# A change to a kernel

A Trainium2 kernel in raw Bass. Each change is traced through the code before it is run; then its result is given, and at the end why.

## The inputs

From the reference program:

~~~python
kernel_name = 'mk_cond_resid_d1_seqx_r2_8d1098'
_drawn_inputs = setup_inputs
def setup_inputs(seed: int=0):
    np.random.seed(seed)
    _w = jnp.asarray
    def _rec_inputs():
        import jax
        import jax.numpy as jnp
        _rk = jax.random.key(seed)
        x = -0.0003929 + 0.9999 * jax.random.normal(jax.random.fold_in(_rk, 1), (64, 128, 2048), jnp.float32)
        _lenS = 128 - jax.random.randint(jax.random.fold_in(_rk, 7), (64,), 0, max(1, 128 // 4) + 1, jnp.int32)
        _lenS2 = 128 - jax.random.randint(jax.random.fold_in(_rk, 8), (64,), 0, max(1, 128 // 4) + 1, jnp.int32)
        itok_B_8_3872 = jax.random.randint(jax.random.fold_in(_rk, 11), (64,), 8, 3873, jnp.int32)
        return (x, itok_B_8_3872)
    x, itok_B_8_3872 = _rec_inputs()
    def _L0_cond_setup():
        import math
        import jax, jax.numpy as jnp
        import numpy as np
        H, N, B, L = (128, 64, 16, 2048)
        DT_MIN, DT_MAX = (0.001, 0.1)
        def _get_kernel(log_dt, C, log_A_real, A_imag, length):
            Cc = C[..., 0] + 1j * C[..., 1]
            dt = jnp.exp(log_dt)
            A = -jnp.exp(log_A_real) + 1j * A_imag
            dtA = A * dt[:, None]
            P = dtA[:, :, None] * jnp.arange(length, dtype=jnp.float32)
            Cs = Cc * (jnp.exp(dtA) - 1.0) / A
            K = 2.0 * jnp.einsum('hn,hnl->hl', Cs, jnp.exp(P)).real
            return K
        key = jax.random.key(seed)
        ks = jax.random.split(key, 6)
        u = jax.random.normal(ks[0], (B, H, L), dtype=jnp.float32)
        length = jax.random.randint(ks[1], (B,), 0, L)
        log_dt = jax.random.uniform(ks[2], (H,), dtype=jnp.float32) * (math.log(DT_MAX) - math.log(DT_MIN)) + math.log(DT_MIN)
        C = jax.random.normal(ks[3], (H, N, 2), dtype=jnp.float32)
        log_A_real = jnp.log(0.5 * jnp.ones((H, N), dtype=jnp.float32))
        A_imag = math.pi * jnp.broadcast_to(jnp.arange(N, dtype=jnp.float32), (H, N))
        D = jax.random.normal(ks[4], (H,), dtype=jnp.float32)
        return {'u': u, 'length': length, 'log_dt': log_dt, 'C': C, 'log_A_real': log_A_real, 'A_imag': A_imag, 'D': D}
    _L0_cond_all = _L0_cond_setup()
    _L0_cond_in = {k: v for k, v in _L0_cond_all.items() if k in ('log_dt', 'C', 'log_A_real', 'A_imag', 'D')}
    del _L0_cond_all
    return {'x': x, 'itok_B_8_3872': itok_B_8_3872, 'L0_cond_log_dt': _L0_cond_in['log_dt'], 'L0_cond_C': _L0_cond_in['C'], 'L0_cond_log_A_real': _L0_cond_in['log_A_real'], 'L0_cond_A_imag': _L0_cond_in['A_imag'], 'L0_cond_D': _L0_cond_in['D']}
def setup_inputs(seed=0):
    import zlib
    import numpy as np
    out = dict(_drawn_inputs(seed))
    spreads = {'L0_cond_log_A_real': (-0.6931471824645996, 0.2)}
    factors = {}
    for name, (base, spread) in spreads.items():
        noise = np.random.default_rng([zlib.crc32(name.encode()), seed]).standard_normal(out[name].shape)
        drawn = base * np.exp(spread * noise) if base else spread * noise
        out[name] = jnp.asarray(drawn.astype(out[name].dtype))
    for name, factor in factors.items():
        out[name] = (out[name] * factor).astype(out[name].dtype)
    return out
~~~

## The kernel

This version passes the check below. Lines that stand in the diff are not repeated here, as marked.

~~~python
import math
from contextlib import ExitStack
import concourse.bass as bass
from concourse import mybir
ALU = mybir.AluOpType
ACT = mybir.ActivationFunctionType
F32 = mybir.dt.float32
F32R = mybir.dt.float32r
I32 = mybir.dt.int32
B, H, L, N = 64, 128, 2048, 64
P = 128
BLK = 128
CHUNK = 2 * BLK
HALF = L // 2
# ... lines 15 to 21 stand in the diff
POWERS = [2 ** k for k in range(11)]
NPOW = len(POWERS)
ZCOLS = [(1, 7), (2, 6), (3, 5), (5, 8)]
HOPS = [(1, 7, 1), (1, 6, 2), (0, 4, 4)]
S_X1, S_X2, S_Y1, S_Y2, S_R = 16, 17, 18, 19, 20
NSPEC = 26
def s4d_kernel(nc, x, length, log_dt, C, log_A_real, A_imag, D, out):
    ctx = ExitStack()
    with ctx:
        def sb(name, shape, dt=F32):
            return ctx.enter_context(nc.sbuf_tensor(name, shape, dt))
        def sem(name):
            return ctx.enter_context(nc.semaphore(name))
        krows = nc.dram_tensor("krows", [H, KROW], F32)
        prm = sb("prm", [P, 1 + N])
        cin = sb("cin", [P, 2 * N])
        aim = sb("aim", [P, N])
        drow = sb("drow", [1, H])
        ilen = sb("ilen", [P, 1], I32)
        flen = sb("flen", [P, 1])
        ex0 = sb("ex0", [P, 1 + N])
        wide = sb("wide", [P, 3 * NPOW * N])
        em1 = sb("em1", [P, N])
        cs = sb("cs", [P, 8, N])
        nat = sb("nat", [P, NSPEC, P])
        spec = sb("spec", [P, NSPEC, H])
        ident = sb("ident", [P, P])
# ... lines 49 to 56 stand in the diff
        q4 = sb("q4", [P, H * 8])
        RV = sb("RV", [P, H, 12])
        bsel = sb("bsel", [P, H, SQ])
        onei = sb("onei", [1, 8, SQ])
# ... lines 61 to 74 stand in the diff
        pf = [sb(f"pf{i}", [P, 2, CHUNK]) for i in range(2)]
        fhi = [sb(f"fhi{i}", [P, CHUNK], F32R) for i in range(2)]
        flo = [sb(f"flo{i}", [P, CHUNK], F32R) for i in range(2)]
        traw = [sb(f"traw{i}", [P, CHUNK]) for i in range(2)]
        thi = [sb(f"thi{i}", [P, CHUNK], F32R) for i in range(2)]
        tlo = [sb(f"tlo{i}", [P, CHUNK], F32R) for i in range(2)]
        npn = NPOW * N
# ... lines 82 to 88 stand in the diff
        ti = wide[:, 2 * npn:3 * npn].bitcast(I32)
        dexp = wide[0:1, 0:H * SQ].rearrange("p (h i) -> p h i", i=SQ)
        ksb = nat[:, 0:SQ, :]
        def bank(name):
            return ctx.enter_context(nc.psum_tensor(name, [P, 512], F32))
        xt = [bank("xt_even"), bank("xt_odd")]
        vb = bank("vb")
        tab = bank("tab")
        yb = [[bank(f"y{i}{k}") for k in range(2)] for i in range(2)]
        pro = [xt[0], xt[1], vb, tab, yb[0][0], yb[0][1], yb[1][0]]
        s_prm = sem("s_prm")
        s_len = sem("s_len")
        s_pool0 = sem("s_pool0")
        s_dve = sem("s_dve")
# ... lines 103 to 112 stand in the diff
        s_gpa = sem("s_gpa")
        s_kz = sem("s_kz")
        s_kd = sem("s_kd")
        s_x = [sem(f"s_x{i}") for i in range(SLOTS)]
        s_out = [sem(f"s_out{i}") for i in range(SLOTS)]
        s_t = [sem(f"s_t{i}") for i in range(2)]
        s_tr = sem("s_tr")
        s_et = sem("s_et")
        s_in = sem("s_in")
# ... lines 122 to 130 stand in the diff
        s_elo = sem("s_elo")
        s_fhi = sem("s_fhi")
        s_flo = sem("s_flo")
        s_thi = sem("s_thi")
        s_tlo = sem("s_tlo")
        s_pred = sem("s_pred")
        s_pf = sem("s_pf")
        s_r = sem("s_r")
        x_v = x.rearrange("b h (m f t) -> h f b m t", f=2, t=CHUNK)
        o_v = out.rearrange("b h (m f t) -> h f b m t", f=2, t=CHUNK)
        def groups(eng, body):
            for j in range(SLOTS):
                body(0, j)
# ... lines 144 to 168 stand in the diff
                link(eng.tensor_tensor(b, t2[:, part, :, old], s, ALU.mult))
                link(eng.tensor_tensor(t1[:, part, :, new], a, b, ALU.subtract))
                eng.tensor_tensor(a, t2[:, part, :, old], c, ALU.mult)
                link(eng.tensor_tensor(b, t1[:, part, :, old], s, ALU.mult))
                link(eng.tensor_tensor(t2[:, part, :, new], a, b, ALU.add))
                m *= 2
        block = ctx.enter_context(nc.Block())
        @block.sync
        def _(sp):
            sp.dma_start(prm[:, 0:1], log_dt.rearrange("(h a) -> h a", a=1)).then_inc(s_prm, 16)
            sp.dma_start(prm[:, 1:1 + N], log_A_real).then_inc(s_prm, 16)
            sp.dma_start(cin[:], C.rearrange("h n c -> h (n c)")).then_inc(s_prm, 16)
            sp.dma_start(aim[:], A_imag).then_inc(s_prm, 16)
            sp.dma_start(drow[:], D.rearrange("(a h) -> a h", a=1)).then_inc(s_prm, 16)
            for f in range(2):
# ... lines 184 to 198 stand in the diff
            sp.wait_ge(s_ksb, 4)
            for c in range(8):
                dst = bass.AP(krows.ap().tensor, c * KROW, [[SQ, SQ], [8 * KROW, SQ], [1, SQ]])
                sp.dma_start(dst, ksb[c * SQ:(c + 1) * SQ, :, c * SQ:(c + 1) * SQ]).then_inc(s_kd, 16)
            sp.wait_ge(s_kz, 16)
# ... lines 204 to 227 stand in the diff
            def link(ins):
                done[0] += 1
                ins.then_inc(s_gp, 1)
                pool.wait_ge(s_gp, done[0])
            link(pool.memset(zpad[:], 0.0))
            link(pool.memset(ident[:], 0.0))
            link(pool.affine_select(out=ident[:], in_=ident[:], compare_op=ALU.not_equal, fill=1.0, base=0,
                                    pattern=[[-1, P]], channel_multiplier=1))
            link(pool.tensor_tensor(dmask[:], ident[:, 0:N], ident[:, N:2 * N], ALU.add))
            link(pool.memset(onei[:], 0.0))
# ... lines 238 to 329 stand in the diff
            def link(ins):
                done[0] += 1
                ins.then_inc(s_dve, 1)
                dve.wait_ge(s_dve, done[0])
            LOG2E = 1.0 / math.log(2.0)
            LN2A = 0.693359375
            LN2B = math.log(2.0) - LN2A
            ROUND = 1.5 * 2.0 ** 23
            def exp(dst, src, n, minus1=None):
                k, r, q, i = ta[:, 0:n], tb[:, 0:n], tc_[:, 0:n], ti[:, 0:n]
                link(dve.tensor_scalar(r, src, -87.0, 87.0, ALU.max, ALU.min))
                link(dve.tensor_scalar(k, r, LOG2E, ROUND, ALU.mult, ALU.add))
                link(dve.tensor_scalar(k, k, ROUND, None, ALU.subtract))
                link(dve.scalar_tensor_tensor(out=r, in0=k, scalar=-LN2A, in1=r, op0=ALU.mult, op1=ALU.add))
                link(dve.scalar_tensor_tensor(out=r, in0=k, scalar=-LN2B, in1=r, op0=ALU.mult, op1=ALU.add))
                dve.tensor_scalar(i, k, 127.0, float(2 ** 23), ALU.add, ALU.mult)
                link(dve.tensor_scalar(q, r, 1.0 / math.factorial(7), None, ALU.mult))
                for d in range(6, 0, -1):
                    link(dve.scalar_tensor_tensor(out=q, in0=q, scalar=1.0 / math.factorial(d), in1=r,
                                                  op0=ALU.add, op1=ALU.mult))
                two_k = i.bitcast(F32)
                link(dve.scalar_tensor_tensor(out=dst, in0=q, scalar=1.0, in1=two_k, op0=ALU.add, op1=ALU.mult))
                if minus1 is not None:
                    m = minus1.shape[1]
                    link(dve.tensor_tensor(q[:, 0:m], q[:, 0:m], two_k[:, 0:m], ALU.mult))
                    link(dve.scalar_tensor_tensor(out=minus1, in0=two_k[:, 0:m], scalar=-1.0, in1=q[:, 0:m],
                                                  op0=ALU.add, op1=ALU.add))
            dve.wait_ge(s_prm, 16 * 5)
            exp(ex0[:], prm[:], 1 + N)
            dt = ex0[:, 0:1]
            link(dve.tensor_scalar(arg[:, 0, :], ex0[:, 1:1 + N], dt, -1.0, ALU.mult, ALU.mult))
            link(dve.tensor_scalar(ang[:, 0, :], aim[:], dt, None, ALU.mult))
            for k in range(1, NPOW):
                dve.tensor_scalar(arg[:, k, :], arg[:, 0, :], float(POWERS[k]), None, ALU.mult)
                ins = dve.tensor_scalar(ang[:, k, :], ang[:, 0, :], float(POWERS[k]), None, ALU.mult)
            link(ins)
            c1 = 6.28125
            c2 = round((2 * math.pi - c1) * 2 ** 21) / 2 ** 21
            c3 = 2 * math.pi - c1 - c2
            flat = ang.rearrange("p k n -> p (k n)")
            link(dve.tensor_scalar(ta, flat, 1.0 / (2 * math.pi), ROUND, ALU.mult, ALU.add))
            link(dve.tensor_scalar(ta, ta, ROUND, None, ALU.subtract))
            for c in (c1, c2, c3):
                link(dve.scalar_tensor_tensor(out=flat, in0=ta, scalar=-c, in1=flat, op0=ALU.mult, op1=ALU.add))
            link(dve.tensor_scalar(flat, flat, 3.1415925, -3.1415925, ALU.min, ALU.max))
            dve.tensor_copy(cs[:, 0, 0:1], ex0[:, 0:1]).then_inc(s_ang, 1)
            exp(mag.rearrange("p k n -> p (k n)"), arg.rearrange("p k n -> p (k n)"), NPOW * N, em1[:])
            dve.wait_ge(s_sin, 1)
            m, s, f = (t.rearrange("p k n -> p (k n)") for t in (mag, sh, sn))
# ... lines 379 to 385 stand in the diff
            l1i = lim[:, 0, :]
            dve.tensor_tensor(dn, ar, ar, ALU.mult)
            link(dve.tensor_tensor(t1, ai, ai, ALU.mult))
            link(dve.tensor_tensor(dn, dn, t1, ALU.add))
            link(dve.reciprocal(dn, dn))
            dve.tensor_tensor(n1, l1i, ai, ALU.mult)
            link(dve.tensor_tensor(t1, l1r, ar, ALU.mult))
            link(dve.tensor_tensor(n1, n1, t1, ALU.subtract))
            dve.tensor_tensor(n2, l1r, ai, ALU.mult)
            link(dve.tensor_tensor(t1, l1i, ar, ALU.mult))
            link(dve.scalar_tensor_tensor(out=n2, in0=n2, scalar=-1.0, in1=t1, op0=ALU.mult, op1=ALU.subtract))
            link(dve.tensor_tensor(n1, n1, dn, ALU.mult))
            link(dve.tensor_tensor(n2, n2, dn, ALU.mult))
            c_re = cin[:].rearrange("p (n c) -> p c n", c=2)[:, 0, :]
            c_im = cin[:].rearrange("p (n c) -> p c n", c=2)[:, 1, :]
            dve.tensor_tensor(cr, c_re, n1, ALU.mult)
            link(dve.tensor_tensor(t1, c_im, n2, ALU.mult))
            link(dve.tensor_tensor(cr, cr, t1, ALU.subtract))
            dve.tensor_tensor(ci, c_re, n2, ALU.mult)
            link(dve.tensor_tensor(t1, c_im, n1, ALU.mult))
            link(dve.tensor_tensor(ci, ci, t1, ALU.add))
# ... lines 407 to 415 stand in the diff
            put(S_X2, im, lre[:, 0, :], -1.0)
            put(S_Y1, re, cr, 2.0)
            put(S_Y1, im, ci, -2.0)
            put(S_Y2, re, ci, 2.0)
            put(S_Y2, im, cr, 2.0)
            for q in range(3):
                put(S_R + 2 * q, re, lre[:, 8 + q, :])
                put(S_R + 2 * q, im, lim[:, 8 + q, :], -1.0)
                put(S_R + 2 * q + 1, re, lim[:, 8 + q, :])
                ins = put(S_R + 2 * q + 1, im, lre[:, 8 + q, :])
            ins.then_inc(s_nat, 1)
            dve.wait_ge(s_len, 32)
            link(dve.tensor_copy(flen[:], ilen[:]))
            dve.wait_ge(s_pool0, 1)
            link(dve.tensor_scalar(mask[:], mask[:], flen[:, 0:1], None, ALU.is_lt))
            for k in range(2):
# ... lines 432 to 507 stand in the diff
                mm = pe.matmul(o, onei[:].rearrange("p c i -> p (c i)"),
# ... lines 509 to 587 stand in the diff
    import concourse.bacc as _bacc
    from concourse import mybir as _mybir
    from concourse.bass_utils import run_bass_kernel_spmd as _run
    nc = _bacc.Bacc("TRN2", target_bir_lowering=False, num_devices=1)
    arrays, args = {}, []
    for name in _INS:
        a = _np.ascontiguousarray(inputs[name])
        arrays[f"in_{name}_dram"] = a
        args.append(nc.dram_tensor(f"in_{name}_dram", a.shape, _mybir.dt.from_np(a.dtype), kind="ExternalInput").ap())
    out = nc.dram_tensor("out_0_dram", inputs["x"].shape, _mybir.dt.float32, kind="ExternalOutput").ap()
    s4d_kernel(nc, *args, out)
    r = _run(nc, [arrays], core_ids=[0])
    return r.results[0]["out_0_dram"]
~~~

## The check

Each version is built for the chip and then run in the instruction-level simulator with its race detector on. The run must end, and the outputs must be finite and agree with the reference within bounds. A version can fail by a data race, a semaphore race, a deadlock, NaN or inf, wrong values, a read of memory that it has not written, or a refusal by the build. The simulator fills memory that was never written with NaN and refuses most reads of bytes that still belong to an earlier tile.

## Change 1, to the kernel above

~~~diff
--- before.py
+++ after.py
@@ -15,7 +15,7 @@
 CPH = HALF // CHUNK
 NC = 2 * CPH
 SQ = 16
-SLOTS = 4
+SLOTS = 6
 GROUPS = H // SLOTS
 KROW = 384
 PAD = BLK - 1
@@ -49,8 +49,8 @@
         dmask = sb("dmask", [P, N])
         W1 = sb("W1", [P, 2, H, SQ])
         W2 = sb("W2", [P, 2, H, SQ])
-        B1 = sb("B1", [P, 2, H, SQ])
-        B2 = sb("B2", [P, 2, H, SQ])
+        B1 = sb("B1", [P, 1, H, SQ])
+        B2 = sb("B2", [P, 1, H, SQ])
         q1 = sb("q1", [P, H * 8])
         q2 = sb("q2", [P, H * 8])
         q3 = sb("q3", [P, H * 8])
@@ -61,14 +61,13 @@
         zpad = sb("zpad", [P, PAD + 2])
         mask = sb("mask", [P, HALF], I32)
         xs = [sb(f"xs{i}", [P, HALF]) for i in range(SLOTS)]
-        uhi = [sb(f"uhi{i}", [P, NC * B], F32R) for i in range(2)]
-        ulo = [sb(f"ulo{i}", [P, NC * B], F32R) for i in range(2)]
+        uhi = [[sb(f"uhi{i}{p}", [P, NC * B], F32R) for p in range(2)] for i in range(2)]
+        ulo = [[sb(f"ulo{i}{p}", [P, NC * B], F32R) for p in range(2)] for i in range(2)]
         uod = [sb(f"uod{i}", [P, NC * B]) for i in range(2)]
         zhi = [sb(f"zhi{i}", [P, NC * B], F32R) for i in range(2)]
         zlo = [sb(f"zlo{i}", [P, NC * B], F32R) for i in range(2)]
-        ehi = [sb(f"ehi{i}", [P, P], F32R) for i in range(2)]
-        elo = [sb(f"elo{i}", [P, P], F32R) for i in range(2)]
-        eod = [sb(f"eod{i}", [P, P]) for i in range(2)]
+        ehi = [sb(f"ehi{i}", [P, 2 * P], F32R) for i in range(2)]
+        elo = [sb(f"elo{i}", [P, 2 * P], F32R) for i in range(2)]
         rot = [sb(f"rot{i}", [P, 12, N], F32R) for i in range(2)]
         tw1 = sb("tw1", [P, 2, SQ, SQ])
         tw2 = sb("tw2", [P, 2, SQ, SQ])
@@ -82,7 +81,7 @@
         def view(t, a=0):
             return t[:, a:a + npn].rearrange("p (k n) -> p k n", n=N)
         ta, tb, tc_, arg = q1[:, 0:npn], q2[:, 0:npn], q3[:, 0:npn], view(q4)
-        mag, lre = view(xs[2]), view(xs[3])
+        mag, lre = view(xs[4]), view(xs[5])
         flatb = bsel[:].rearrange("p h i -> p (h i)")
         sn, sh = view(flatb), view(flatb, npn)
         ang, lim = view(wide), view(wide, npn)
@@ -103,10 +102,15 @@
         s_gp = sem("s_gp")
         s_ang = sem("s_ang")
         s_sin = sem("s_sin")
+        s_lam = sem("s_lam")
+        s_nata = sem("s_nata")
         s_nat = sem("s_nat")
         s_turn = sem("s_turn")
         s_spec = sem("s_spec")
         s_btab = sem("s_btab")
+        s_dexp = sem("s_dexp")
+        s_ytab = sem("s_ytab")
+        s_bsel = sem("s_bsel")
         s_tabs = sem("s_tabs")
         s_k = sem("s_k")
         s_ksb = sem("s_ksb")
@@ -122,9 +126,9 @@
         s_l = sem("s_l")
         s_intra = sem("s_intra")
         s_y = sem("s_y")
-        s_uhi = sem("s_uhi")
+        s_uhi = [sem(f"s_uhi{p}") for p in range(2)]
+        s_ulo = [sem(f"s_ulo{p}") for p in range(2)]
         s_uod = sem("s_uod")
-        s_ulo = sem("s_ulo")
         s_zhi = sem("s_zhi")
         s_zlo = sem("s_zlo")
         s_ehi = sem("s_ehi")
@@ -144,25 +148,21 @@
             with eng.Fori(1, GROUPS - 1) as g:
                 for j in range(SLOTS):
                     body(g, j)
-            for j in range(SLOTS):
-                body(GROUPS - 1, j)
-        def forward(t):
-            return t[:, 1, :].rearrange("p (i j) -> p i j", j=SQ)[:, ::-1, :]
-        def three_d(t):
-            return t[:].rearrange("p (i j) -> p i j", j=SQ)
+            for h in range((GROUPS - 1) * SLOTS, H):
+                body(h // SLOTS, h % SLOTS)
+        def on(g, j, d):
+            return g + (j + d) // SLOTS, (j + d) % SLOTS
         def chan(g, j):
             return g * SLOTS + j
-        def is_last(g, j, ahead=1):
-            return isinstance(g, int) and chan(g, j) + ahead >= H
-        def is_first(g, j, back=1):
-            return isinstance(g, int) and chan(g, j) < back
-        def double(eng, link, t1, t2, part, back, first, ua, ub):
+        def exists(g, j, d):
+            return not isinstance(g, int) or 0 <= chan(g, j) + d < H
+        def double(eng, link, t1, t2, part, first, ua, ub):
             m = 1
             for k in range(4):
                 c = spec[:, 2 * (first + k), :].unsqueeze(2).broadcast_to([P, H, m])
                 s = spec[:, 2 * (first + k) + 1, :].unsqueeze(2).broadcast_to([P, H, m])
-                old = slice(SQ - m, SQ) if back else slice(0, m)
-                new = slice(SQ - 2 * m, SQ - m) if back else slice(m, 2 * m)
+                old = slice(SQ - m, SQ)
+                new = slice(SQ - 2 * m, SQ - m)
                 a = ua[:, 0:H * m].rearrange("p (h m) -> p h m", m=m)
                 b = ub[:, 0:H * m].rearrange("p (h m) -> p h m", m=m)
                 eng.tensor_tensor(a, t1[:, part, :, old], c, ALU.mult)
@@ -184,15 +184,16 @@
                 sp.dma_start(ilen[f * B:(f + 1) * B, :], length.rearrange("(b a) -> b a", a=1)).then_inc(s_len, 16)
             def load_x(g, j):
                 for f in range(2):
-                    sp.dma_start(xs[j][f * B:(f + 1) * B, :].rearrange("p (m t) -> p m t", t=CHUNK), x_v[chan(g, j), f]).then_inc(s_x[j], 16)
-            def store(h, j):
+                    sp.dma_start(xs[j][f * B:(f + 1) * B, :].rearrange("p (m t) -> p m t", t=CHUNK),
+                                 x_v[chan(g, j), f]).then_inc(s_x[j], 16)
+            def store(g, j):
                 for f in range(2):
-                    sp.dma_start(o_v[h, f], xs[j][f * B:(f + 1) * B, :].rearrange("p (m t) -> p m t", t=CHUNK)).then_inc(s_out[j], 16)
+                    sp.dma_start(o_v[chan(g, j), f],
+                                 xs[j][f * B:(f + 1) * B, :].rearrange("p (m t) -> p m t", t=CHUNK)).then_inc(s_out[j], 16)
             def load_t(g, j):
-                row = krows.ap()
-                src = bass.AP(row.tensor, chan(g, j) * KROW, [[1, P], [1, CHUNK]])
+                src = bass.AP(krows.ap().tensor, chan(g, j) * KROW, [[1, P], [1, CHUNK]])
                 sp.dma_start(traw[j % 2][:], src).then_inc(s_t[j % 2], 16)
-            for j in range(2):
+            for j in range(3):
                 load_x(0, j)
             sp.wait_ge(s_pool0, 1)
             sp.dma_start(krows.ap()[:, CHUNK:CHUNK + PAD], zpad[:, 0:PAD]).then_inc(s_kz, 16)
@@ -204,24 +205,23 @@
             sp.wait_ge(s_kd, 16 * 8)
             for j in range(2):
                 load_t(0, j)
-            def channel(g, j):
+            def slot(g, j):
                 h = chan(g, j)
-                if not is_first(g, j):
-                    pj = (j - 1) % SLOTS
+                if exists(g, j, 3):
+                    if exists(g, j, -3):
+                        sp.wait_ge(s_out[(j + 3) % SLOTS], 32 * on(g, j, 3)[0])
+                    load_x(*on(g, j, 3))
+                if exists(g, j, 2):
+                    sp.wait_ge(s_intra, h + 1)
+                    load_t(*on(g, j, 2))
+                if exists(g, j, -1):
                     sp.wait_ge(s_pred, 2 * h)
-                    store(h - 1, pj)
-                if not is_last(g, j, 2):
-                    if not is_first(g, j, 2):
-                        k = (g if j >= 2 else g - 1)
-                        sp.wait_ge(s_out[(j + 2) % SLOTS], 32 * (k + 1))
-                    load_x(g + (j + 2) // SLOTS, (j + 2) % SLOTS)
-                    sp.wait_ge(s_intra, h + 1)
-                    load_t(g + (j + 2) // SLOTS, (j + 2) % SLOTS)
-            groups(sp, channel)
+                    store(*on(g, j, -1))
+            groups(sp, slot)
             sp.wait_ge(s_pred, 2 * H)
-            store(H - 1, SLOTS - 1)
+            store((H - 1) // SLOTS, (H - 1) % SLOTS)
             for j in range(SLOTS):
-                sp.wait_ge(s_out[j], 32 * GROUPS)
+                sp.wait_ge(s_out[j], 32 * len(range(j, H, SLOTS)))
         @block.gpsimd
         def _(pool):
             done = [0]
@@ -238,92 +238,109 @@
             link(pool.memset(onei[:, :, SQ - 1:SQ], 1.0))
             link(pool.iota(mask[0:B, :], pattern=[[2 * CHUNK, CPH], [1, CHUNK]], base=0, channel_multiplier=0))
             link(pool.iota(mask[B:P, :], pattern=[[2 * CHUNK, CPH], [1, CHUNK]], base=CHUNK, channel_multiplier=0))
-            pool.memset(B1[:, 1, :, 0:1], 1.0)
-            pool.memset(B2[:, 1, :, 0:1], 0.0).then_inc(s_pool0, 1)
+            pool.memset(B1[:, 0, :, SQ - 1:SQ], 1.0)
+            pool.memset(B2[:, 0, :, SQ - 1:SQ], 0.0).then_inc(s_pool0, 1)
             pool.wait_ge(s_pool0, 1)
             pool.wait_ge(s_spec, 7)
-            double(pool, link, B1, B2, 1, False, 0, q3, q4)
+            double(pool, link, B1, B2, 0, 0, q3, q4)
+            pool.drain().then_inc(s_btab, 1)
             link(pool.memset(dexp, 0.0))
             pool.wait_ge(s_prm, 16 * 5)
-            pool.tensor_scalar(dexp[:, :, SQ - 1], drow[:], 1.0, None, ALU.add)
-            pool.tensor_copy(B1[:, 0, :, :], B1[:, 1, :, ::-1])
-            link(pool.tensor_copy(B2[:, 0, :, :], B2[:, 1, :, ::-1]))
-            link(pool.tensor_copy(bsel[0:N], B1[0:N, 0, :, :]))
-            pool.tensor_copy(bsel[N:P], B2[N:P, 0, :, :]).then_inc(s_btab, 1)
-            pool.wait_ge(s_btab, 1)
+            pool.tensor_scalar(dexp[:, :, SQ - 1], drow[:], 1.0, None, ALU.add).then_inc(s_dexp, 1)
             pool.wait_ge(s_tabs, 1)
             def channel(g, j):
                 h, k = chan(g, j), j % 2
-                if not is_first(g, j, 2):
+                if exists(g, j, -2):
                     pool.wait_ge(s_et, h - 1)
                     pool.wait_ge(s_flo, h - 1)
                 w1 = W1[:, :, h].unsqueeze(3).broadcast_to([P, 2, SQ, SQ])
                 w2 = W2[:, :, h].unsqueeze(3).broadcast_to([P, 2, SQ, SQ])
-                b1 = B1[:, :, h].unsqueeze(2).broadcast_to([P, 2, SQ, SQ])
-                b2 = B2[:, :, h].unsqueeze(2).broadcast_to([P, 2, SQ, SQ])
-                if not is_first(g, j, 1):
+                b1 = B1[:, 0, h].unsqueeze(1).unsqueeze(1).broadcast_to([P, 2, SQ, SQ])
+                b2 = B2[:, 0, h].unsqueeze(1).unsqueeze(1).broadcast_to([P, 2, SQ, SQ])
+                if exists(g, j, -1):
                     pool.wait_ge(s_pf, h)
                 pool.tensor_tensor(tw1[:], w1, b1, ALU.mult).then_inc(s_gpa, 1)
                 pool.tensor_tensor(tw2[:], w2, b2, ALU.mult).then_inc(s_gpa, 1)
                 pool.wait_ge(s_gpa, 2 * h + 2)
                 pool.tensor_tensor(pf[k][:], tw1[:].rearrange("p a b c -> p a (b c)"),
                                    tw2[:].rearrange("p a b c -> p a (b c)"), ALU.subtract).then_inc(s_pf, 1)
-                if not is_first(g, j, 2):
+                if exists(g, j, -2):
                     pool.wait_ge(s_l, 3 * h - 3)
                 pool.tensor_tensor(rot[k][:], dmask[:].unsqueeze(1).broadcast_to([P, 12, N]),
                                    RV[:, h].unsqueeze(2).broadcast_to([P, 12, N]), ALU.mult).then_inc(s_r, 1)
             groups(pool, channel)
         @block.scalar
         def _(act):
+            def copy(dst, src):
+                return act.activation(dst, src, ACT.Copy)
             act.wait_ge(s_ang, 1)
             flat = ang.rearrange("p k n -> p (k n)")
             act.activation(sn.rearrange("p k n -> p (k n)"), flat, ACT.Sin)
             act.activation(sh.rearrange("p k n -> p (k n)"), flat, ACT.Sin, scale=0.5).then_inc(s_sin, 1)
+            act.wait_ge(s_lam, 1)
+            for part in (slice(0, N), slice(N, 2 * N)):
+                copy(nat[:, 0:16:2, part], lre[:, 0:8, :])
+                ins = copy(nat[:, 1:16:2, part], lim[:, 0:8, :])
+            ins.then_inc(s_nata, 1)
             for q in range((NSPEC + 3) // 4):
                 n = min(4, NSPEC - 4 * q)
                 act.wait_ge(s_turn, q + 1)
-                act.activation(spec[:, 4 * q:4 * q + n, :].rearrange("p a h -> p (a h)"), pro[q][:, 0:n * P],
-                               ACT.Copy).then_inc(s_spec, 1)
+                copy(spec[:, 4 * q:4 * q + n, :].rearrange("p a h -> p (a h)"), pro[q][:, 0:n * P]).then_inc(s_spec, 1)
+            act.wait_ge(s_btab, 1)
+            copy(bsel[0:N], B1[0:N, 0]).then_inc(s_bsel, 1)
+            copy(bsel[N:P], B2[N:P, 0]).then_inc(s_bsel, 1)
             for q in range(4):
                 act.wait_ge(s_k, q + 1)
-                act.activation(ksb[:, 4 * q:4 * q + 4, :].rearrange("p a h -> p (a h)"), pro[q][:],
-                               ACT.Copy).then_inc(s_ksb, 1)
-            def turned(g, j):
-                h, k = chan(g, j), j % 2
-                act.wait_ge(s_tr, 2 * h + 1)
-                act.activation(uhi[k][:], xt[0][:], ACT.Copy).then_inc(s_uhi, 1)
-                act.wait_ge(s_tr, 2 * h + 2)
-                act.activation(uod[k][:], xt[1][:], ACT.Copy).then_inc(s_uod, 1)
-            def tables(g, j):
-                h, k = chan(g, j), j % 2
-                act.wait_ge(s_et, h + 1)
-                act.activation(eod[k][:], tab[:, P:2 * P], ACT.Copy)
-                act.activation(ehi[k][:], tab[:, 0:P], ACT.Copy).then_inc(s_ehi, 1)
-                act.activation(three_d(fhi[k]), forward(pf[k]), ACT.Copy).then_inc(s_fhi, 1)
-                act.wait_ge(s_t[k], 16 * (2 * g + j // 2 + 1))
-                act.activation(thi[k][:], traw[k][:, ::-1], ACT.Copy).then_inc(s_thi, 1)
-            def states(g, j, level):
-                k = j % 2
+                copy(ksb[:, 4 * q:4 * q + 4, :].rearrange("p a h -> p (a h)"), pro[q][:]).then_inc(s_ksb, 1)
+            def x_high(g, j, par):
+                act.wait_ge(s_tr, 2 * chan(g, j) + 1 + par)
+                copy(uhi[j % 2][par][:], xt[par][:]).then_inc(s_uhi[par], 1)
+            def x_odd(g, j):
+                act.wait_ge(s_tr, 2 * chan(g, j) + 2)
+                copy(uod[j % 2][:], xt[1][:]).then_inc(s_uod, 1)
+            def e_high(g, j):
+                act.wait_ge(s_et, chan(g, j) + 1)
+                copy(ehi[j % 2][:], tab[:, 0:2 * P]).then_inc(s_ehi, 1)
+            def f_high(g, j):
+                act.wait_ge(s_pf, chan(g, j) + 1)
+                copy(fhi[j % 2][:], pf[j % 2][:, 1, ::-1]).then_inc(s_fhi, 1)
+            def t_high(g, j):
+                act.wait_ge(s_t[j % 2], 16 * (chan(g, 0) // 2 + j // 2 + 1))
+                copy(thi[j % 2][:], traw[j % 2][:, ::-1]).then_inc(s_thi, 1)
+            def z_high(g, j, level):
+                h = chan(g, j)
+                if level:
+                    act.wait_ge(s_l, 3 * h + level)
+                else:
+                    act.wait_ge(s_in, h + 1)
                 a, b = (B * c for c in ZCOLS[level])
-                act.activation(zhi[k][:, a:b], vb[:, a:b], ACT.Copy).then_inc(s_zhi, 1)
-            tables(0, 0)
-            turned(0, 0)
-            def channel(g, j):
-                h = chan(g, j)
-                nxt = (g + (j + 1) // SLOTS, (j + 1) % SLOTS)
-                act.wait_ge(s_in, h + 1)
-                states(g, j, 0)
-                act.wait_ge(s_l, 3 * h + 1)
-                states(g, j, 1)
-                if not is_last(g, j):
-                    tables(*nxt)
-                act.wait_ge(s_l, 3 * h + 2)
-                states(g, j, 2)
-                act.wait_ge(s_l, 3 * h + 3)
-                states(g, j, 3)
-                if not is_last(g, j):
-                    turned(*nxt)
-            groups(act, channel)
+                copy(zhi[j % 2][:, a:b], vb[:, a:b]).then_inc(s_zhi, 1)
+            def slot(g, j):
+                one, two = on(g, j, 1), on(g, j, 2)
+                has1, has2 = exists(g, j, 1), exists(g, j, 2)
+                if has1:
+                    f_high(*one)
+                    z_high(*one, 0)
+                    t_high(*one)
+                    z_high(*one, 1)
+                if has2:
+                    x_high(*two, 0)
+                if has1:
+                    z_high(*one, 2)
+                if has2:
+                    x_high(*two, 1)
+                    e_high(*two)
+                if has1:
+                    z_high(*one, 3)
+                if has2:
+                    x_odd(*two)
+            act.wait_ge(s_ksb, 4)
+            e_high(0, 0)
+            x_high(0, 0, 0)
+            x_high(0, 0, 1)
+            x_odd(0, 0)
+            slot(-1, SLOTS - 1)
+            groups(act, slot)
         @block.vector
         def _(dve):
             done = [0]
@@ -379,7 +396,8 @@
             link(dve.scalar_tensor_tensor(out=ta, in0=s, scalar=-2.0, in1=s, op0=ALU.mult, op1=ALU.mult))
             dve.tensor_tensor(lim.rearrange("p k n -> p (k n)"), m, f, ALU.mult)
             link(dve.tensor_tensor(ta, m, ta, ALU.mult))
-            link(dve.tensor_tensor(lre.rearrange("p k n -> p (k n)"), m, ta, ALU.add))
+            dve.tensor_tensor(lre.rearrange("p k n -> p (k n)"), m, ta, ALU.add).then_inc(s_lam, 1)
+            dve.wait_ge(s_lam, 1)
             l1r, l1i, n1, n2, dn, t1, cr, ci = (cs[:, i, :] for i in range(8))
             ar, ai = ex0[:, 1:1 + N], aim[:]
             link(dve.tensor_tensor(l1r, em1[:], ta[:, 0:N], ALU.add))
@@ -407,9 +425,6 @@
             re, im = slice(0, N), slice(N, 2 * N)
             def put(row, part, src, factor=1.0):
                 return dve.tensor_scalar(nat[:, row, part], src, factor, None, ALU.mult)
-            for part in (re, im):
-                dve.tensor_copy(nat[:, 0:16:2, part], lre[:, 0:8, :])
-                dve.tensor_copy(nat[:, 1:16:2, part], lim[:, 0:8, :])
             put(S_X1, re, lre[:, 0, :])
             put(S_X1, im, lim[:, 0, :])
             put(S_X2, re, lim[:, 0, :])
@@ -432,76 +447,90 @@
                 dve.memset(zhi[k][:, 0:B].bitcast(F32), 0.0)
                 dve.memset(zlo[k][:, 0:B].bitcast(F32), 0.0)
             dve.wait_ge(s_spec, 7)
+            dve.tensor_copy(W1[:, 1, :, SQ - 1], spec[:, S_Y1, :])
+            dve.tensor_copy(W2[:, 1, :, SQ - 1], spec[:, S_Y2, :])
             dve.tensor_copy(W1[:, 0, :, SQ - 1], spec[:, S_X1, :])
-            dve.tensor_copy(W2[:, 0, :, SQ - 1], spec[:, S_X2, :])
-            dve.tensor_copy(W1[:, 1, :, SQ - 1], spec[:, S_Y1, :])
-            link(dve.tensor_copy(W2[:, 1, :, SQ - 1], spec[:, S_Y2, :]))
-            double(dve, link, W1, W2, 1, True, 4, q1, q2)
-            double(dve, link, W1, W2, 0, True, 4, q1, q2)
+            link(dve.tensor_copy(W2[:, 0, :, SQ - 1], spec[:, S_X2, :]))
+            double(dve, link, W1, W2, 1, 4, q1, q2)
+            dve.tensor_copy(cs[:, 0, 0:1], ex0[:, 0:1]).then_inc(s_ytab, 1)
+            double(dve, link, W1, W2, 0, 4, q1, q2)
             rv = RV[:].rearrange("p h (q l c) -> p q l c h", q=3, l=2)
             for q in range(3):
                 link(dve.tensor_copy(rv[:, q, 0].bitcast(F32R), spec[:, S_R + 2 * q:S_R + 2 * q + 2, :]))
                 link(dve.tensor_tensor(rv[:, q, 1], spec[:, S_R + 2 * q:S_R + 2 * q + 2, :], rv[:, q, 0],
                                        ALU.subtract))
             dve.tensor_copy(cs[:, 0, 0:1], ex0[:, 0:1]).then_inc(s_tabs, 1)
-            def states(g, j, level):
-                h, k = chan(g, j), j % 2
+            def less(dst, src, high):
+                return dve.tensor_tensor(dst, src, high.bitcast(F32), ALU.subtract)
+            def x_low(g, j, par):
+                dve.wait_ge(s_uhi[par], chan(g, j) + 1)
+                less(ulo[j % 2][par][:], xt[par][:], uhi[j % 2][par][:]).then_inc(s_ulo[par], 1)
+            def e_low(g, j):
+                dve.wait_ge(s_ehi, chan(g, j) + 1)
+                less(elo[j % 2][:], tab[:, 0:2 * P], ehi[j % 2][:]).then_inc(s_elo, 1)
+            def f_low(g, j):
+                dve.wait_ge(s_fhi, chan(g, j) + 1)
+                less(flo[j % 2][:], pf[j % 2][:, 1, ::-1], fhi[j % 2][:]).then_inc(s_flo, 1)
+            def t_low(g, j):
+                dve.wait_ge(s_thi, chan(g, j) + 1)
+                less(tlo[j % 2][:], traw[j % 2][:, ::-1], thi[j % 2][:]).then_inc(s_tlo, 1)
+            def z_low(g, j, level):
                 a, b = (B * c for c in ZCOLS[level])
-                dve.wait_ge(s_zhi, 4 * h + level + 1)
-                dve.tensor_tensor(zlo[k][:, a:b], vb[:, a:b], zhi[k][:, a:b].bitcast(F32),
-                                  ALU.subtract).then_inc(s_zlo, 1)
-            def turned(g, j):
-                h, k = chan(g, j), j % 2
-                dve.wait_ge(s_uhi, h + 1)
-                dve.tensor_tensor(ulo[k][:], xt[0][:], uhi[k][:].bitcast(F32), ALU.subtract).then_inc(s_ulo, 1)
-            def tables(g, j):
-                h, k = chan(g, j), j % 2
-                dve.wait_ge(s_ehi, h + 1)
-                dve.tensor_tensor(elo[k][:], tab[:, 0:P], ehi[k][:].bitcast(F32), ALU.subtract).then_inc(s_elo, 1)
-                dve.wait_ge(s_fhi, h + 1)
-                dve.tensor_tensor(three_d(flo[k]), forward(pf[k]), three_d(fhi[k]).bitcast(F32),
-                                  ALU.subtract).then_inc(s_flo, 1)
-                dve.wait_ge(s_thi, h + 1)
-                dve.tensor_tensor(tlo[k][:], traw[k][:, ::-1], thi[k][:].bitcast(F32), ALU.subtract).then_inc(s_tlo, 1)
+                dve.wait_ge(s_zhi, 4 * chan(g, j) + level + 1)
+                less(zlo[j % 2][:, a:b], vb[:, a:b], zhi[j % 2][:, a:b]).then_inc(s_zlo, 1)
             def choose(g, j, part):
                 a = part * 512
                 dve.copy_predicated(xs[j][:, a:a + 512], mask[:, a:a + 512], yb[j % 2][part][:]).then_inc(s_pred, 1)
-            tables(0, 0)
-            turned(0, 0)
-            def channel(g, j):
+            def slot(g, j):
                 h = chan(g, j)
-                nxt = (g + (j + 1) // SLOTS, (j + 1) % SLOTS)
-                prv = (g if j else g - 1, (j - 1) % SLOTS)
-                if not is_first(g, j):
+                one, two, back = on(g, j, 1), on(g, j, 2), on(g, j, -1)
+                has1, has2, hasb = exists(g, j, 1), exists(g, j, 2), exists(g, j, -1)
+                if hasb:
                     dve.wait_ge(s_y, 2 * h)
-                states(g, j, 0)
-                if not is_first(g, j):
-                    choose(*prv, 0)
-                states(g, j, 1)
-                if not is_last(g, j):
-                    tables(*nxt)
-                states(g, j, 2)
-                if not is_first(g, j):
-                    choose(*prv, 1)
-                states(g, j, 3)
-                if not is_last(g, j):
-                    turned(*nxt)
-            groups(dve, channel)
+                if has1:
+                    f_low(*one)
+                if hasb:
+                    choose(*back, 0)
+                if has1:
+                    z_low(*one, 0)
+                if hasb:
+                    choose(*back, 1)
+                if has1:
+                    t_low(*one)
+                    z_low(*one, 1)
+                if has2:
+                    x_low(*two, 0)
+                if has1:
+                    z_low(*one, 2)
+                if has2:
+                    e_low(*two)
+                if has1:
+                    z_low(*one, 3)
+                if has2:
+                    x_low(*two, 1)
+            e_low(0, 0)
+            x_low(0, 0, 0)
+            x_low(0, 0, 1)
+            slot(-1, SLOTS - 1)
+            groups(dve, slot)
             for part in range(2):
                 dve.wait_ge(s_y, 2 * H - 1 + part)
-                choose(GROUPS - 1, SLOTS - 1, part)
+                choose((H - 1) // SLOTS, (H - 1) % SLOTS, part)
         @block.tensor
         def _(pe):
             pe.wait_ge(s_pool0, 1)
-            pe.wait_ge(s_nat, 1)
+            pe.wait_ge(s_nata, 1)
             for q in range((NSPEC + 3) // 4):
                 n = min(4, NSPEC - 4 * q)
+                if q == 4:
+                    pe.wait_ge(s_nat, 1)
                 for r in range(n):
                     mm = pe.transpose(pro[q][:, r * P:(r + 1) * P], nat[:, 4 * q + r, :], ident[:])
                 mm.then_inc(s_turn, 1)
             pe.wait_ge(s_spec, 7)
-            pe.wait_ge(s_btab, 1)
-            pe.wait_ge(s_tabs, 1)
+            pe.wait_ge(s_bsel, 2)
+            pe.wait_ge(s_dexp, 1)
+            pe.wait_ge(s_ytab, 1)
             for g in range(H // 8):
                 o = pro[g // 4][:, (g % 4) * P:(g % 4 + 1) * P]
                 pe.matmul(o, W1[:, 1, 8 * g:8 * g + 8, :].rearrange("p c i -> p (c i)"), bsel[:, 8 * g:8 * g + 8, :].rearrange("p c i -> p (c i)"), start=True, stop=False)
@@ -509,79 +538,105 @@
                                dexp[:, 8 * g:8 * g + 8, :].rearrange("p c i -> p (c i)"), start=False, stop=True)
                 if g % 4 == 3:
                     mm.then_inc(s_k, 1)
-            def turn_x(g, j):
-                h = chan(g, j)
+            def turn_x(g, j, par):
                 pe.wait_ge(s_x[j], 32 * (g + 1))
-                for par in range(2):
-                    for c in range(CPH):
-                        b = 2 * c + par
-                        mm = pe.transpose(xt[par][:, c * P:(c + 1) * P], xs[j][:, b * BLK:(b + 1) * BLK], ident[:])
-                    mm.then_inc(s_tr, 1)
+                for c in range(CPH):
+                    b = 2 * c + par
+                    mm = pe.transpose(xt[par][:, c * P:(c + 1) * P], xs[j][:, b * BLK:(b + 1) * BLK], ident[:])
+                mm.then_inc(s_tr, 1)
             def turn_e(g, j):
-                h, k = chan(g, j), j % 2
-                pe.wait_ge(s_pf, h + 1)
-                pe.transpose(tab[:, 0:P], pf[k][:, 0, 0:P], ident[:])
-                pe.transpose(tab[:, P:2 * P], pf[k][:, 0, P:2 * P], ident[:]).then_inc(s_et, 1)
+                pe.wait_ge(s_pf, chan(g, j) + 1)
+                pe.transpose(tab[:, 0:P], pf[j % 2][:, 0, 0:P], ident[:])
+                pe.transpose(tab[:, P:2 * P], pf[j % 2][:, 0, P:2 * P], ident[:]).then_inc(s_et, 1)
             def three(o, a_hi, a_lo, b_hi, b_lo, start, stop):
                 pe.matmul(o, a_hi, b_hi, start=start, stop=False, skip_group_check=True)
                 pe.matmul(o, a_hi, b_lo, start=False, stop=False, skip_group_check=True)
                 return pe.matmul(o, a_lo, b_hi, start=False, stop=stop, skip_group_check=True)
-            def toeplitz(g, j, c):
-                k = j % 2
-                o = yb[k][c // 2][:, (c % 2) * CHUNK:(c % 2 + 1) * CHUNK]
-                b = slice(c * P, (c + 1) * P)
-                three(o, uhi[k][:, b], ulo[k][:, b], thi[k][:], tlo[k][:], c % 2 == 0, False)
-                return pe.matmul(o[:, BLK:2 * BLK], uod[k][:, b], traw[k][:, :BLK - 1:-1], start=False, stop=False,
-                                 skip_group_check=True)
+            def chunk_sums(g, j):
+                h, k = chan(g, j), j % 2
+                cols = slice(0, (NC - 1) * B)
+                pe.wait_ge(s_elo, h + 1)
+                if exists(g, j, -1):
+                    pe.wait_ge(s_zlo, 4 * h)
+                for par in range(2):
+                    pe.wait_ge(s_ulo[par], h + 1)
+                    e = slice(par * P, (par + 1) * P)
+                    mm = three(vb[:, B:NC * B], ehi[k][:, e], elo[k][:, e], uhi[k][par][:, cols],
+                               ulo[k][par][:, cols], par == 0, False)
+                mm.then_inc(s_in, 1)
             def hop(g, j, level):
-                k = j % 2
+                h, k = chan(g, j), j % 2
+                if level == 0:
+                    pe.wait_ge(s_r, h + 1)
+                pe.wait_ge(s_zlo, 4 * h + level + 1)
                 a, b, by = HOPS[level]
-                w = [rot[k][:, 4 * level + 2 * i:4 * level + 2 * i + 2, :].rearrange("p c n -> p (c n)") for i in range(2)]
+                w = [rot[k][:, 4 * level + 2 * i:4 * level + 2 * i + 2, :].rearrange("p c n -> p (c n)")
+                     for i in range(2)]
                 cols = slice(B * a, B * b)
                 three(vb[:, B * (a + by):B * (b + by)], w[0], w[1], zhi[k][:, cols], zlo[k][:, cols], False,
                       level == 2).then_inc(s_l, 1)
+            def y_cols(g, j, c):
+                return yb[j % 2][c // 2][:, (c % 2) * CHUNK:(c % 2 + 1) * CHUNK]
+            def toep_even(g, j, c):
+                k, b = j % 2, slice(c * P, (c + 1) * P)
+                if c == 0:
+                    pe.wait_ge(s_tlo, chan(g, j) + 1)
+                    if exists(g, j, -2):
+                        pe.wait_ge(s_pred, 2 * chan(g, j) - 2)
+                three(y_cols(g, j, c), uhi[k][0][:, b], ulo[k][0][:, b], thi[k][:], tlo[k][:], c % 2 == 0, False)
+            def toep_odd(g, j, c):
+                k, b = j % 2, slice(c * P, (c + 1) * P)
+                if c == 0:
+                    pe.wait_ge(s_uod, chan(g, j) + 1)
+                mm = pe.matmul(y_cols(g, j, c)[:, BLK:2 * BLK], uod[k][:, b], traw[k][:, :BLK - 1:-1], start=False,
+                               stop=False, skip_group_check=True)
+                if c == CPH - 1:
+                    mm.then_inc(s_intra, 1)
+            def from_state(g, j, c):
+                k, b = j % 2, slice(c * P, (c + 1) * P)
+                if c == 0:
+                    pe.wait_ge(s_flo, chan(g, j) + 1)
+                mm = three(y_cols(g, j, c), zhi[k][:, b], zlo[k][:, b], fhi[k][:], flo[k][:], False, c % 2 == 1)
+                if c % 2:
+                    mm.then_inc(s_y, 1)
+            def slot(g, j):
+                here, one, two = (g, j), on(g, j, 1), on(g, j, 2)
+                has0, has1, has2 = exists(g, j, 0), exists(g, j, 1), exists(g, j, 2)
+                if has1:
+                    chunk_sums(*one)
+                if has0:
+                    pe.wait_ge(s_zlo, 4 * chan(g, j) + 4)
+                    toep_even(*here, 0)
+                    toep_odd(*here, 0)
+                    toep_even(*here, 1)
+                    toep_odd(*here, 1)
+                    toep_even(*here, 2)
+                if has1:
+                    hop(*one, 0)
+                if has0:
+                    toep_odd(*here, 2)
+                    toep_even(*here, 3)
+                    toep_odd(*here, 3)
+                if has2:
+                    turn_x(*two, 0)
+                if has1:
+                    hop(*one, 1)
+                if has2:
+                    turn_x(*two, 1)
+                    turn_e(*two)
+                if has0:
+                    from_state(*here, 0)
+                if has1:
+                    hop(*one, 2)
+                if has0:
+                    for c in range(1, CPH):
+                        from_state(*here, c)
             pe.wait_ge(s_ksb, 4)
             turn_e(0, 0)
-            turn_x(0, 0)
-            def channel(g, j):
-                h, k = chan(g, j), j % 2
-                nxt = (g + (j + 1) // SLOTS, (j + 1) % SLOTS)
-                pe.wait_ge(s_uod, h + 1)
-                pe.wait_ge(s_ulo, h + 1)
-                pe.wait_ge(s_elo, h + 1)
-                if not is_first(g, j):
-                    pe.wait_ge(s_zlo, 4 * h)
-                cols = slice(0, (NC - 1) * B)
-                o = vb[:, B:NC * B]
-                three(o, ehi[k][:], elo[k][:], uhi[k][:, cols], ulo[k][:, cols], True, False)
-                pe.matmul(o, eod[k][:], uod[k][:, cols], start=False, stop=False, skip_group_check=True).then_inc(s_in, 1)
-                pe.wait_ge(s_tlo, h + 1)
-                if not is_first(g, j, 2):
-                    pe.wait_ge(s_pred, 2 * h - 2)
-                toeplitz(g, j, 0)
-                toeplitz(g, j, 1)
-                pe.wait_ge(s_r, h + 1)
-                pe.wait_ge(s_zlo, 4 * h + 1)
-                hop(g, j, 0)
-                toeplitz(g, j, 2)
-                if not is_last(g, j):
-                    turn_e(*nxt)
-                pe.wait_ge(s_zlo, 4 * h + 2)
-                hop(g, j, 1)
-                toeplitz(g, j, 3).then_inc(s_intra, 1)
-                pe.wait_ge(s_zlo, 4 * h + 3)
-                hop(g, j, 2)
-                if not is_last(g, j):
-                    turn_x(*nxt)
-                pe.wait_ge(s_flo, h + 1)
-                pe.wait_ge(s_zlo, 4 * h + 4)
-                for c in range(CPH):
-                    b = slice(c * P, (c + 1) * P)
-                    mm = three(yb[k][c // 2][:, (c % 2) * CHUNK:(c % 2 + 1) * CHUNK], zhi[k][:, b], zlo[k][:, b],
-                               fhi[k][:], flo[k][:], False, c % 2 == 1)
-                    if c % 2:
-                        mm.then_inc(s_y, 1)
-            groups(pe, channel)
+            turn_x(0, 0, 0)
+            turn_x(0, 0, 1)
+            slot(-1, SLOTS - 1)
+            groups(pe, slot)
 _INS = ['x', 'itok_B_8_3872', 'L0_cond_log_dt', 'L0_cond_C', 'L0_cond_log_A_real', 'L0_cond_A_imag', 'L0_cond_D']
 def kernel(**inputs):
     import numpy as _np
~~~

### Trace

**Step 1. The hunks in order.**
- SLOTS 4→6, so GROUPS = 128 // 6 = 21.
- B1/B2 shrink to one part. `xs` becomes six tiles. `uhi`/`ulo` gain a parity index, `ehi`/`elo` double, `eod` goes.
- `mag`/`lre` move to xs[4]/xs[5].
- New semaphores: s_lam, s_nata, s_dexp, s_ytab, s_bsel; s_uhi and s_ulo become pairs.
- `groups` gets a ragged tail; `on`/`exists` replace `is_last`/`is_first`; `double` only runs backward.
- SP: three preloads, `slot` loads three ahead.
- Pool: reversed B, `drain` for s_btab, broadcast b1/b2.
- ACT: nat and bsel copies, new slot order. DVE: s_lam, s_ytab, new slot order. PE: new slot order, both parities split.

**Step 2. Space.** In bytes per partition:
- The tiles prm through flen take 1548, ex0 260, wide 8448, em1 256 and cs 2048: 12560.
- nat and spec add 26624 (39184); ident and dmask 768 (39952).
- W1 and W2 add 32768 (72720); B1 and B2 16384 (89104); q1..q4 16384 (105488).
- RV 6144, bsel 8192, onei 512, zpad 516 and mask 4096 reach 124948.
- xs 24576 (149524); uhi and ulo 16384 (165908); uod 4096, zhi and zlo 8192 (178196).
- ehi and elo 4096, rot 6144, tw 4096, pf 4096 (196628); fhi, flo, traw, thi and tlo 10240.

The total is 206868, under about 208 KiB. Eight PSUM banks are unchanged. It fits.

**Step 3. Loop tail.** Trips are g=0, the loop 1..19, then h=120..127 as (20,0..5), (21,0), (21,1). All 128 channels are covered. The largest symbolic channel is 119, and 119+3 = 122 < 128; the smallest is 6, and 6-3 = 3. SLOTS is even, so j%2 equals h%2. The s_t value is 16*(3g + j//2 + 1), which is 16*(h//2+1): right.

**Step 4. Prologue.** Could xs[5] be overwritten while lre is still read? Preloads touch xs[0..2]; xs[5] is loaded in SP slot 2, after `sp.wait_ge(s_ksb, 4)`, which follows s_k, the transposes, s_nat and s_nata. Closed. dexp overlays `wide` after s_spec 7, by which time all lim readers are done. PE needs only W1 part 1, finished before s_ytab, while part 0 occupies other bytes. bsel is written by ACT after s_btab and the s_lam wait, so sn/sh are dead.

**Step 5. Values.** B starts at column 15 and doubles downward, so column 15-i holds power i, the old reversed copy. pf part 1 is now reversed in both digits, and `pf[j % 2][:, 1, ::-1]` restores forward order. `chunk_sums` adds both parities with the three-product split. The arithmetic holds.

**Step 6. SP traffic.** Slot h loads h+3 over the tile of h-3, waiting for 32 times its new group number, which is exactly the earlier stores. load_t(h+2) follows s_intra h+1. Closed.

**Step 7. Bank xt[1].** Who reads it? For each channel, `copy(uhi[j % 2][par][:], xt[par][:])` with par=1 and `copy(uod[j % 2][:], xt[1][:])` on ACT, and `less(ulo[j % 2][par][:], xt[par][:], ...)` with par=1 on DVE. In the preamble ACT runs x_high(0,0,1), then x_odd with no further DVE wait; DVE's x_low(0,0,1) waits only for s_uhi[1] ≥ 1, raised before x_odd. Nothing separates the reads by x_odd and x_low(0,0,1) of one bank and the same quadrants. The Trainium skill (PSUM) counts a ScalarE read against a VectorE read in one bank × quadrant as a collision. Before the change, DVE read only xt[0] and ACT's odd copy had xt[1] to itself. Whether the simulator's detector counts a read against a read is not shown, so this stays a possible fault.

Overwriting xt[1] is safe: `turn_x(*two, 1)` follows hop(one,1), whose s_zlo wait leads back to ACT's z_high(one,1), later on the queue than x_odd of channel one.

**Step 8. vb and tab.** Each z_high waits for s_in or s_l, each hop waits for s_zlo, and chunk_sums waits for `4 * h`. turn_e(h+2) follows chunk_sums(h+1), which waited for s_elo h+2. Closed.

**Step 9. uhi, uod, zhi.** x_high(h+2) waits for s_tr from turn_x, issued after toep(h); TensorE matmuls complete in program order by the Trainium skill (TensorE). z_high(h+1,0) waits for s_in h+2, whose matmul follows from_state(h-1). Closed.

**Step 10. fhi.** ACT slot h begins with `f_high(*one)`, writing fhi[(h+1)%2]. Its last reader is from_state(h-1) on PE. Which wait holds the write back? Take h=1: f_high(2) writes fhi[0]; from_state(0, c) reads fhi[0] for c=0..3 in PE slot 0.
- f_high's own wait is `act.wait_ge(s_pf, chan(g, j) + 1)`, s_pf ≥ 3. Pool channel 2 waits for s_et 1, s_flo 1, s_pf 2; the rot before it on Pool (channel 1) has no s_l wait. None comes from from_state(0).
- Earlier on ACT, slot 0 ends with z_high(1,3), waiting for s_l 6, and x_odd(2), waiting for s_tr 6. PE slot 0 issues turn_x(2,1), from_state(0,0), hop(1,2), then from_state(0,1), (0,2), (0,3). s_l 6 therefore covers only c=0.
- s_y, raised at c=1 and c=3, is awaited by DVE (`dve.wait_ge(s_y, 2 * h)`), which protects flo. ACT never waits for it, and f_high precedes z_low, so no DVE increment carries it over.

Nine matmuls remain after hop(1,2), while ACT has only z_high(1,3) and x_odd(2) before f_high(2). The write and those reads are unordered. In the old order `tables(*nxt)` followed the s_l wait on hop(h,0), which PE issues after from_state(h-1); the move to the head of the slot lost that.

**Step 11. thi, pf, rot.** t_high(h+1) waits for s_t, loaded after s_intra h, so toep(h-1) is done. Pool reuse of pf waits for s_et and s_flo of two channels back, rot for s_l. The slot order also has a consistent progression: from_state(h) needs f_low(h), which DVE does in slot h-1. No cycle appears.

**Step 12. Weighing.** Space, values, counts and progress close. The fhi overwrite has no ordering edge from channel 2 onward and repeats every channel. The unordered xt[1] reads come earlier and belong to the same class if counted. The forecast is a data race, on fhi between ScalarE's write and TensorE's reads, or already on bank xt[1].

Verdict before the run: it fails with a data race (chance of passing: 6 in 100).

### Result

The version failed with a data race.

~~~text
PsumBankConflict: PSUM bank conflict (core 0): DVE READ(xt_odd) and the earlier Activation READ(xt_odd) both use PSUM bank 1, partitions 0-31, and nothing orders them: the earlier instruction is Activation instruction #23 and engine DVE is only synchronized with Activation instructions through #22.
Prior Instruction I-848 : ACT Activation wait:S[s_tr]>=2 out=[dt.float32@uod0_set:[[512, 128], [1, 512]]] in=[dt.float32@xt_odd_set:[[512, 128], [1, 512]], 0, 1, 0] func=ActivationFunctionType.Copy  update:S[s_uod]++1
Current Instruction I-1649 : DVE TensorTensor wait:S[s_uhi1]>=1 out=[dt.float32r@ulo01_set:[[512, 128], [1, 512]]] in=[dt.float32@xt_odd_set:[[512, 128], [1, 512]], dt.float32@uhi01_set:[[512, 128], [1, 512]]] op=AluOpType.subtract  update:S[s_ulo1]++1
~~~

## Trying a fix

Step 7: I-848 is ACT's `x_odd(0, 0)`, instruction #23; I-1649, DVE's `x_low(0, 0, 1)`, follows only #22 through `s_uhi1`. DVE must await `s_uod`, already raised there. Step 10's `fhi` overwrite is separate: ACT must await `s_y`, counting both halves of channel h-2.

~~~diff
--- before.py
+++ after.py
@@ -303,4 +303,6 @@
                 copy(ehi[j % 2][:], tab[:, 0:2 * P]).then_inc(s_ehi, 1)
             def f_high(g, j):
+                if exists(g, j, -2):
+                    act.wait_ge(s_y, 2 * chan(g, j) - 2)
                 act.wait_ge(s_pf, chan(g, j) + 1)
                 copy(fhi[j % 2][:], pf[j % 2][:, 1, ::-1]).then_inc(s_fhi, 1)
@@ -465,4 +467,6 @@
             def x_low(g, j, par):
                 dve.wait_ge(s_uhi[par], chan(g, j) + 1)
+                if par:
+                    dve.wait_ge(s_uod, chan(g, j) + 1)
                 less(ulo[j % 2][par][:], xt[par][:], uhi[j % 2][par][:]).then_inc(s_ulo[par], 1)
             def e_low(g, j):
~~~

The first wait puts each odd DVE read after both ACT reads of `xt[1]`. The second puts `f_high(h)` after `from_state(h - 2)`, whose two increments bring `s_y` to 2h-2. Neither closes a cycle: of DVE, `x_odd` needs only earlier work, and those `from_state` calls end one PE slot sooner. Space is unchanged. The remaining risk is a hidden fault in the prologue or in the reordered numerics. Chance of passing: 86 in 100.

The patched version passed the check.

The run confirms that the two waits together pass the check; the patched version was not run on a chip. They cure both faults and keep the change's slot order. No run tested the `s_y` hunk alone, so its need rests on the code.

## Why change 1 failed

The deciding rule is the Trainium skill's (PSUM): a ScalarE read at the same time as a VectorE read of one bank × quadrant raises an error and mostly returns wrong data on trn2, and here nothing orders the two reads. Before the change only ACT read `xt[1]`. For `fhi` the rule is that a tile's last reader must be ordered before its next write; before the change the `s_l` wait did that. This version was not run on a chip here.

The trace in hindsight. The forecast was right, and step 7 decided it. The result settles that step's doubt, "Whether the simulator's detector counts a read against a read is not shown": it does. Step 12 ranked the `fhi` overwrite as the surer fault, but the run stopped first on `xt_odd`. Step 10's race stands on the printed code but was not run to its own message. The patched version lacks it: `act.wait_ge(s_y, 2 * chan(g, j) - 2)` holds `f_high(2)` until `s_y` is 2, when both halves of channel 0 are done.

To carry over. When a change gives a second engine a read of a PSUM bank, check that waits order it against every other engine's access to the same 32-partition quadrants of that bank, reads included. A wait on the first of two copies does not cover the second copy queued behind it.
